# First full raw-semaphore kernel for two gated graph layers, a decay-weighted neighbour sum and two residual layer norms

A Trainium2 kernel in raw Bass, reviewed for correctness before it was run.

## The reference

~~~python
import numpy as np
import jax
import jax.numpy as jnp
def _softmax(x, axis=-1):
    return jax.nn.softmax(x, axis=axis)
def _gelu(x):
    return jax.nn.gelu(x, approximate=True)
def _silu(x):
    return jax.nn.silu(x)
def _sigmoid(x):
    return jax.nn.sigmoid(x)
def _layernorm(x, axis=-1, eps=1e-5):
    m = jnp.mean(x, axis=axis, keepdims=True)
    v = jnp.var(x, axis=axis, keepdims=True)
    return (x - m) / jnp.sqrt(v + eps)
def _scatter_add(tgt, idx, src, axis=0):
    return tgt.at[idx].add(src)
def _segment_sum(src, seg, n):
    return jax.ops.segment_sum(src, seg, n)
kernel_name = 'mk_adj_resnorm_d2_adj_64_ac3c1c'
def setup_inputs(seed: int = 0):
    np.random.seed(seed)
    _w = jnp.asarray
    def _rec_inputs():
        import jax
        import jax.numpy as jnp
        _gk = jax.random.key(seed)
        x = 0.0002141 + 1 * jax.random.normal(jax.random.fold_in(_gk, 1), (4096, 64), jnp.float32)
        _w = (1.0 + jnp.arange(4096, dtype=jnp.float32)) ** -0.5
        _w = _w / _w.mean()
        _pij = jnp.clip(0.000976562 * _w[:, None] * _w[None, :], 0.0, 1.0)
        _a = jax.random.uniform(jax.random.fold_in(_gk, 2), (4096, 4096)) < _pij
        _a = jnp.logical_or(_a, jnp.eye(4096, dtype=bool))
        _af = _a.astype(jnp.float32)
        _af = _af * jax.random.uniform(jax.random.fold_in(_gk, 3), (4096, 4096), jnp.float32, 0.05, 1)
        adj = _af
        return x, adj
    x, adj = _rec_inputs()
    def _L0_gnn_setup():
        import jax, jax.numpy as jnp
        import numpy as np
        N, D = (12288, 64)
        def _ggc(x, adj, W, wih, whh, bih, bhh):
            m = adj @ (x @ W)
            gi = m @ wih.T + bih
            gh = x @ whh.T + bhh
            i_r, i_z, i_n = jnp.split(gi, 3, axis=-1)
            h_r, h_z, h_n = jnp.split(gh, 3, axis=-1)
            r = jax.nn.sigmoid(i_r + h_r)
            z = jax.nn.sigmoid(i_z + h_z)
            n = jnp.tanh(i_n + r * h_n)
            return (1.0 - z) * n + z * x
        key = jax.random.key(seed)
        ks = jax.random.split(key, 8)
        s = 1.0 / np.sqrt(D)
        return {'x': jax.random.normal(ks[0], (N, D), jnp.float32), 'adj': jax.random.uniform(ks[1], (N, N), jnp.float32), 'W1': jax.random.normal(ks[2], (D, D), jnp.float32) * s, 'wih1': jax.random.normal(ks[3], (3 * D, D), jnp.float32) * s, 'whh1': jax.random.normal(ks[4], (3 * D, D), jnp.float32) * s, 'bih1': jnp.zeros((3 * D,), jnp.float32), 'bhh1': jnp.zeros((3 * D,), jnp.float32), 'W2': jax.random.normal(ks[5], (D, D), jnp.float32) * s, 'wih2': jax.random.normal(ks[6], (3 * D, D), jnp.float32) * s, 'whh2': jax.random.normal(ks[7], (3 * D, D), jnp.float32) * s, 'bih2': jnp.zeros((3 * D,), jnp.float32), 'bhh2': jnp.zeros((3 * D,), jnp.float32)}
    _L0_gnn_all = _L0_gnn_setup()
    _L0_gnn_in = {k: v for k, v in _L0_gnn_all.items() if k in ('W1', 'wih1', 'whh1', 'bih1', 'bhh1', 'W2', 'wih2', 'whh2', 'bih2', 'bhh2', )}
    del _L0_gnn_all
    def _L1_gnn_setup():
        import jax, jax.numpy as jnp
        import numpy as np
        N, D_IN, D_OUT = (8192, 64, 64)
        MAX_NEIGH = 100
        DECAY = 0.5
        key = jax.random.key(seed)
        k1, k2, k3, k4 = jax.random.split(key, 4)
        stdv = 1.0 / np.sqrt(D_OUT)
        inputs = {'input': jax.random.normal(k1, (N, D_IN), dtype=jnp.float32), 'adj': jax.random.randint(k2, (N, N), 0, 2).astype(jnp.float32), 'weight': jax.random.uniform(k3, (D_IN, D_OUT), minval=-stdv, maxval=stdv, dtype=jnp.float32), 'bias': jax.random.uniform(k4, (D_OUT,), minval=-stdv, maxval=stdv, dtype=jnp.float32)}
        return inputs
    _L1_gnn_all = _L1_gnn_setup()
    _L1_gnn_in = {k: v for k, v in _L1_gnn_all.items() if k in ('weight', 'bias', )}
    del _L1_gnn_all
    return {
        "x": x,
        "adj": adj,
        "L0_gnn_W1": _L0_gnn_in["W1"],
        "L0_gnn_wih1": _L0_gnn_in["wih1"],
        "L0_gnn_whh1": _L0_gnn_in["whh1"],
        "L0_gnn_bih1": _L0_gnn_in["bih1"],
        "L0_gnn_bhh1": _L0_gnn_in["bhh1"],
        "L0_gnn_W2": _L0_gnn_in["W2"],
        "L0_gnn_wih2": _L0_gnn_in["wih2"],
        "L0_gnn_whh2": _L0_gnn_in["whh2"],
        "L0_gnn_bih2": _L0_gnn_in["bih2"],
        "L0_gnn_bhh2": _L0_gnn_in["bhh2"],
        "L1_gnn_weight": _L1_gnn_in["weight"],
        "L1_gnn_bias": _L1_gnn_in["bias"],
    }
def reference(x, adj, L0_gnn_W1, L0_gnn_wih1, L0_gnn_whh1, L0_gnn_bih1, L0_gnn_bhh1, L0_gnn_W2, L0_gnn_wih2, L0_gnn_whh2, L0_gnn_bih2, L0_gnn_bhh2, L1_gnn_weight, L1_gnn_bias):
    import jax
    import jax.numpy as jnp
    def _L0_gnn_ref(x, adj, W1, wih1, whh1, bih1, bhh1, W2, wih2, whh2, bih2, bhh2):
        import jax, jax.numpy as jnp
        import numpy as np
        N, D = (12288, 64)
        def _ggc(x, adj, W, wih, whh, bih, bhh):
            m = adj @ (x @ W)
            gi = m @ wih.T + bih
            gh = x @ whh.T + bhh
            i_r, i_z, i_n = jnp.split(gi, 3, axis=-1)
            h_r, h_z, h_n = jnp.split(gh, 3, axis=-1)
            r = jax.nn.sigmoid(i_r + h_r)
            z = jax.nn.sigmoid(i_z + h_z)
            n = jnp.tanh(i_n + r * h_n)
            return (1.0 - z) * n + z * x
        h = jax.nn.relu(_ggc(x, adj, W1, wih1, whh1, bih1, bhh1))
        return jax.nn.relu(_ggc(h, adj, W2, wih2, whh2, bih2, bhh2))
    def _L1_gnn_ref(input, adj, weight, bias):
        import jax, jax.numpy as jnp
        import numpy as np
        N, D_IN, D_OUT = (8192, 64, 64)
        MAX_NEIGH = 100
        DECAY = 0.5
        support = input @ weight
        mask = (adj != 0).astype(support.dtype)
        rank = jnp.cumsum(mask, axis=1)
        deg = rank[:, -1:]
        k = jnp.minimum(deg, float(MAX_NEIGH))
        pos = rank - (deg - k)
        w = mask * jnp.where(pos > 0, DECAY ** (k - pos), 0.0)
        out = w @ support + bias
        return out
    x = _layernorm(x + _L0_gnn_ref(x, adj, L0_gnn_W1, L0_gnn_wih1, L0_gnn_whh1, L0_gnn_bih1, L0_gnn_bhh1, L0_gnn_W2, L0_gnn_wih2, L0_gnn_whh2, L0_gnn_bih2, L0_gnn_bhh2), axis=-1)
    x = _layernorm(x + _L1_gnn_ref(x, adj, L1_gnn_weight, L1_gnn_bias), axis=-1)
    return x
_drawn_inputs = setup_inputs
def setup_inputs(seed=0):
    import zlib
    import numpy as np
    out = dict(_drawn_inputs(seed))
    spreads = {'L0_gnn_bih1': (0.0, 0.391),
     'L0_gnn_bhh1': (0.0, 0.636),
     'L0_gnn_bih2': (0.0, 0.1),
     'L0_gnn_bhh2': (0.0, 0.377)}
    factors = {}
    for name, (base, spread) in spreads.items():
        noise = np.random.default_rng([zlib.crc32(name.encode()), seed]).standard_normal(out[name].shape)
        drawn = base * np.exp(spread * noise) if base else spread * noise
        out[name] = jnp.asarray(drawn.astype(out[name].dtype))
    for name, factor in factors.items():
        out[name] = (out[name] * factor).astype(out[name].dtype)
    return out
~~~

## The kernel

A first version; none has passed the check yet.

The kernel streams the transposed adjacency twice, in 512-row chunks, using hand-placed semaphores on all engines. Pass 1 computes the first gated layer. It also turns each nonzero into a one-byte exponent code derived from the count of later neighbours, so the decay weights stay in SBUF. Pass 2 computes the second gated layer and the first norm, then expands the codes into bf16 powers of two and multiplies them with an fp16 high/low split of the scaled support. The tail turns the accumulated sums back to node order, adds residual and bias, normalises, and stores through a two-slot output buffer.

~~~python
from contextlib import ExitStack
import concourse.bass as bass
from concourse import mybir
F32 = mybir.dt.float32
BF16 = mybir.dt.bfloat16
F16 = mybir.dt.float16
U8 = mybir.dt.uint8
U16 = mybir.dt.uint16
I32 = mybir.dt.int32
ALU = mybir.AluOpType
ACT = mybir.ActivationFunctionType
AX_X = mybir.AxisListType.X
P = 128
N = 4096
D = 64
CW = 512
NCH = N // CW
KT = CW // P
NT = N // P
NP = NT // 2
PW = 2 * CW
SLOTS = 8
RING = 4
NEIGH = 100
BIG = 128
CODE_SHIFT = 27
EXP_ONE = 1 << 23
EPS = 1e-5
RSUMS = 2 * (NP - 1)
Q_GATES, Q_SIG, Q_T, Q_TANH, Q_H, Q_RELU = 1, 1, 2, 3, 4, 5
Q_NODE, Q_NODE_OUT = 6, 7
Q_X1T, Q_SUP, Q_SPLIT = 9, 10, 10
Q_STATE = 15
BLOCKS_LAG1 = {12: 0, 13: 1, 14: 2, 15: 3}
BLOCKS_LAG2 = {0: 4, 2: 5, 3: 6, 4: 7}
def build(nc, adj_t, x_t, x, w1, w2, wih1_t, whh1_t, wih2_t, whh2_t, bih1, bhh1, bih2, bhh2,
          weight_t, bias, out, h_dram):
    with ExitStack() as ctx:
        def sb(name, shape, dt):
            return ctx.enter_context(nc.sbuf_tensor(name, shape, dt))
        def sem(name):
            return ctx.enter_context(nc.semaphore(name))
        codes = sb("codes", [P, NCH * NT * CW], U8)
        x_t_sb = codes[0:D, (NCH - 1) * NT * CW:].bitcast(F32)
        stream = sb("stream", [P, SLOTS, PW], F32)
        s_in = sb("s_in", [P, NT * D], F32)
        x1b = s_in
        s_mid = sb("s_mid", [P, NT * D], F32)
        shared = sb("shared", [P, NCH * CW], F32)
        out_acc = shared[:, :]
        masks = shared[:, 0:RING * CW].bitcast(BF16)
        rsums = shared[:, RING * CW:2 * RING * CW].bitcast(BF16)
        wexp = sb("wexp", [P, 2, KT * CW], BF16)
        mx = sb("mx", [P, CW], F32)
        m_high_t = sb("m_high_t", [P, CW], F32)
        m_high = m_high_t[0:D, :]
        t_n = m_high_t[D:P, :]
        rz = sb("rz", [P, CW], F32)
        x1_t_n = sb("x1_t_n", [P, CW], F32)
        x1_t = x1_t_n[0:D, :]
        n_g = x1_t_n[D:P, :]
        h_c = sb("h_c", [P, CW], F32)
        x_n = sb("x_n", [P, KT, D], F32)
        y = sb("y", [P, KT, D], F32)
        sq = sb("sq", [P, KT, D], F32)
        x1 = sb("x1", [P, KT, D], F32)
        o_n = sb("o_n", [P, 2, KT, D], F32)
        stat = sb("stat", [P, 5, KT], F32)
        mhalf = sb("mhalf", [P, KT], F32)
        sup = sb("sup", [P, KT, 2, D], F16)
        w_rz = [sb(f"w_rz{i}", [P, P], F32) for i in range(2)]
        w_n = [sb(f"w_n{i}", [P, P], F32) for i in range(2)]
        w12 = sb("w12", [P, D], F32)
        b_i = sb("b_i", [P, 2], F32)
        b_h = sb("b_h", [P, 2], F32)
        b_rz = sb("b_rz", [P, 2], F32)
        b_n = sb("b_n", [P, 2], F32)
        w_t = sb("w_t", [P, D], F32)
        w_max = sb("w_max", [P, 4], F32)
        diag_s = sb("diag_s", [P, D], F32)
        unscale = sb("unscale", [P, D], F32)
        w_s = sb("w_s", [D, D], F32)
        bias_b = sb("bias_b", [P, KT, D], F32)
        ident = sb("ident", [P, P], F32)
        ident2 = sb("ident2", [P, D], F32)
        tri = sb("tri", [P, P], BF16)
        ones = sb("ones", [P, P], BF16)
        code_bias = sb("code_bias", [P, 1], F32)
        bank = [ctx.enter_context(nc.psum_tensor(f"bank{i}", [P, CW], F32)) for i in range(4)]
        m_acc, rz_ps, n_ps, node_ps = bank
        wide = [ctx.enter_context(nc.psum_tensor(f"wide{i}", [P, PW], F32)) for i in range(2)]
        cnt = wide
        out_ps = [wide[0][:, 0:CW], wide[1][:, 0:CW]]
        x_loaded = sem("x_loaded")
        consts_loaded = sem("consts_loaded")
        adj_in = [sem(f"adj_in{i}") for i in range(SLOTS)]
        pair_used = sem("pair_used")
        mask_made = sem("mask_made")
        rsum_made = sem("rsum_made")
        cnt_done = sem("cnt_done")
        codes_made = sem("codes_made")
        xw_done = sem("xw_done")
        xw_copied = sem("xw_copied")
        high_copied = sem("high_copied")
        low_copied = sem("low_copied")
        m_ready = sem("m_ready")
        state_in = sem("state_in")
        gates_done = sem("gates_done")
        rz_made = sem("rz_made")
        t_made = sem("t_made")
        n_made = sem("n_made")
        d_made = sem("d_made")
        h_made = sem("h_made")
        h_stored = sem("h_stored")
        node_done = sem("node_done")
        s_mid_made = sem("s_mid_made")
        x_n_in = sem("x_n_in")
        y_made = sem("y_made")
        stats = sem("stats")
        var_made = sem("var_made")
        rstd_made = sem("rstd_made")
        x1_made = sem("x1_made")
        x1b_made = sem("x1b_made")
        x1t_done = sem("x1t_done")
        x1t_copied = sem("x1t_copied")
        sup_done = sem("sup_done")
        sup_high = sem("sup_high")
        sup_made = sem("sup_made")
        wexp_made = sem("wexp_made")
        block_done = sem("block_done")
        acc_zeroed = sem("acc_zeroed")
        acc_added = sem("acc_added")
        turned = sem("turned")
        o_made = sem("o_made")
        out_stored = sem("out_stored")
        set_pool = sem("set_pool")
        set_dve = sem("set_dve")
        scale_made = sem("scale_made")
        set_pe = sem("set_pe")
        w_s_made = sem("w_s_made")
        LAYER_CONSTS = 16
        NODE_USES = NCH - 1
        block = ctx.enter_context(nc.Block())
        @block.sync
        def _(sp):
            def load(n, q, src, freed):
                if freed is not None:
                    sp.wait_ge(pair_used, freed)
                    if n == 1:
                        sp.wait_ge(mask_made, freed)
                sp.dma_start(stream[:, q % SLOTS, :], src).then_inc(adj_in[q % SLOTS], 16)
            def state(g, src):
                if g is not None:
                    sp.wait_ge(d_made, g)
                sp.dma_start(mx[D:P, :], src).then_inc(state_in, 16)
            def pass1(ic, first):
                for q in range(NP):
                    if q == Q_STATE:
                        state(None if first else 3 * ic - 2, x_t[:, bass.ts(ic, CW)])
                    load(1, q, adj_t[ic, NP - 1 - q],
                         None if first and q < SLOTS else ic * NP + q - SLOTS + 1)
            def pass2(ic, first):
                for q in range(NP):
                    if q == Q_STATE:
                        sp.wait_ge(h_stored, 16 * (ic + 1))
                        state(3 * (NCH + ic) - 2, h_dram[:, bass.ts(ic, CW)])
                        if not first:
                            sp.wait_ge(y_made, ic)
                        sp.dma_start(x_n[:, :, :], x[ic]).then_inc(x_n_in, 16)
                    load(1 if first and q < SLOTS else 2, q, adj_t[ic, q],
                         (NCH + ic) * NP + q - SLOTS + 1)
            pass1(0, True)
            with sp.Fori(1, NCH) as ic:
                pass1(ic, False)
            pass2(0, True)
            with sp.Fori(1, NCH) as ic:
                pass2(ic, False)
            for b in range(NCH):
                sp.wait_ge(o_made, b + 1)
                sp.dma_start(out[b], o_n[:, b % 2, :, :]).then_inc(out_stored, 16)
            sp.wait_ge(out_stored, 16 * NCH)
            sp.wait_ge(h_stored, 16 * NCH)
        @block.tensor
        def _(pe):
            pe.wait_ge(x_loaded, 32)
            targets = [rz_ps[:, :], n_ps[:, :], node_ps[:, :], cnt[0][:, 0:CW], cnt[0][:, CW:PW],
                       cnt[1][:, 0:CW], cnt[1][:, CW:PW]]
            for u in range(NCH):
                c = NCH - 1 - u
                if u == 7:
                    pe.wait_ge(xw_copied, 1)
                for k in range(KT):
                    last = nc.tensor.matmul(targets[u % 7][:, k * D:(k + 1) * D],
                                            x_t_sb[:, (c * KT + k) * P:(c * KT + k + 1) * P],
                                            w12[0:D, :], start=True, stop=True)
                last.then_inc(xw_done, 1)
            def product(ic, q, pair, s, npass):
                if q % SLOTS == q:
                    pe.wait_ge(adj_in[q % SLOTS], 16 * ((ic + npass * NCH) * (NP // SLOTS) + 1))
                else:
                    pe.wait_ge(adj_in[q % SLOTS], 16 * ((ic + npass * NCH) * (NP // SLOTS) + 2))
                for u in range(2):
                    t = 2 * pair + u
                    last = nc.tensor.matmul(m_acc[D * u:D * (u + 1), :], s[:, t * D:(t + 1) * D],
                                            stream[:, q % SLOTS, u * CW:(u + 1) * CW],
                                            start=(q == 0), stop=(q == NP - 1))
                last.then_inc(pair_used, 1)
            def counts(ic, q, early):
                pe.wait_ge(mask_made, ic * NP + q + 1)
                if not early:
                    pe.wait_ge(codes_made, ic * NP + q - 1)
                r = q % RING
                m = [masks[:, r * PW + u * CW:r * PW + (u + 1) * CW] for u in range(2)]
                s = [rsums[:, r * PW + u * CW:r * PW + (u + 1) * CW] for u in range(2)]
                c = cnt[q % 2]
                nc.tensor.matmul(c[:, CW:PW], tri[:, :], m[1], start=True, stop=(q == 0))
                nc.tensor.matmul(c[:, 0:CW], tri[:, :], m[0], start=True, stop=False)
                if q == 0:
                    nc.tensor.matmul(c[:, 0:CW], ones[:, :], m[1], start=False, stop=True)\
                        .then_inc(cnt_done, 1)
                    return
                pe.wait_ge(rsum_made, ic * RSUMS + 2 * q)
                nc.tensor.matmul(c[:, CW:PW], ones[:, :], s[1], start=False, stop=True)
                nc.tensor.matmul(c[:, 0:CW], ones[:, :], s[0], start=False, stop=True)\
                    .then_inc(cnt_done, 1)
            def gates(g, layer, first):
                pe.wait_ge(m_ready, g + 1)
                pe.wait_ge(state_in, 16 * (g + 1))
                if not first:
                    pe.wait_ge(h_made, g)
                nc.tensor.matmul(rz_ps[:, :], w_rz[layer][:, :], mx[:, :], start=True, stop=True)
                nc.tensor.matmul(n_ps[:, :], w_n[layer][:, :], mx[:, :], start=True, stop=True)\
                    .then_inc(gates_done, 1)
            def node(g, layer, first, freed):
                pe.wait_ge(h_made, g + 1)
                if not first:
                    pe.wait_ge(*freed)
                rhs = (w12, ident2)[layer][D:P, :]
                for k in range(KT):
                    last = nc.tensor.matmul(node_ps[:, k * D:(k + 1) * D],
                                            h_c[D:P, k * P:(k + 1) * P], rhs, start=True, stop=True)
                last.then_inc(node_done, 1)
            def x1_turn(c):
                pe.wait_ge(x1_made, c + 1)
                for k in range(KT):
                    last = nc.tensor.matmul(node_ps[0:D, k * P:(k + 1) * P], x1[:, k, :],
                                            ident[:, :], start=True, stop=True)
                last.then_inc(x1t_done, 1)
            def support(c):
                pe.wait_ge(x1t_copied, c + 1)
                for k in range(KT):
                    last = nc.tensor.matmul(node_ps[:, k * D:(k + 1) * D],
                                            x1_t[:, k * P:(k + 1) * P], w_s[:, :],
                                            start=True, stop=True)
                last.then_inc(sup_done, 1)
            def product_block(c, b, early=False):
                if b == 0:
                    pe.wait_ge(sup_made, c + 1)
                pe.wait_ge(wexp_made, c * NCH + b + 1)
                if not early:
                    pe.wait_ge(acc_added, c * NCH + b - 1)
                for k in range(KT):
                    last = nc.tensor.matmul(out_ps[b % 2], sup[:, k, :, :],
                                            wexp[:, b % 2, k * CW:(k + 1) * CW],
                                            start=(k == 0), stop=(k == KT - 1))
                last.then_inc(block_done, 1)
            def m_acc_free(g):
                pe.wait_ge(high_copied, g)
                pe.wait_ge(low_copied, g)
            def pass1(ic, first, second=False):
                for q in range(NP):
                    if q > 0:
                        product(ic, q, NP - 1 - q, s_in, 0)
                        counts(ic, q - 1, first and q < 3)
                    elif first:
                        product(ic, q, NP - 1 - q, s_in, 0)
                    else:
                        counts(ic - 1, NP - 1, False)
                        m_acc_free(ic)
                        product(ic, q, NP - 1 - q, s_in, 0)
                    if not first:
                        if q == Q_GATES:
                            gates(ic - 1, 0, second)
                        if q == Q_NODE:
                            node(ic - 1, 0, second, (s_mid_made, ic - 1))
            pe.wait_ge(scale_made, 1)
            pe.wait_ge(xw_copied, 3)
            nc.tensor.matmul(node_ps[0:D, 0:D], w_t[0:D, :], diag_s[0:D, :], start=True, stop=True)\
                .then_inc(set_pe, 1)
            pe.wait_ge(xw_copied, NCH)
            pe.wait_ge(set_pool, 6)
            pass1(0, True)
            pe.wait_ge(w_s_made, 1)
            pass1(1, False, True)
            with pe.Fori(2, NCH) as ic:
                pass1(ic, False)
            def pass2(ic, deferred):
                for q in range(NP):
                    if q == 0:
                        if deferred == 0:
                            counts(NCH - 1, NP - 1, False)
                        m_acc_free(NCH + ic)
                    if deferred == 0 and q == 0:
                        pe.wait_ge(s_mid_made, NCH - 1)
                    if deferred == 0 and q == NP - KT // 2:
                        pe.wait_ge(s_mid_made, NCH)
                    product(ic, q, q, s_mid, 1)
                    if q == Q_GATES:
                        gates(NCH + ic - 1, 1 if deferred else 0, False)
                    if q == Q_NODE:
                        if deferred == 0:
                            node(NCH - 1, 0, False, (s_mid_made, NCH - 1))
                        else:
                            node(NCH + ic - 1, 1, deferred == 1, (sup_made, ic - 1))
                    if deferred:
                        if q == Q_X1T:
                            x1_turn(ic - 1)
                        if q == Q_SUP:
                            support(ic - 1)
                        if q in BLOCKS_LAG1:
                            product_block(ic - 1, BLOCKS_LAG1[q], deferred == 1 and BLOCKS_LAG1[q] < 2)
                    if deferred == 2 and q in BLOCKS_LAG2:
                        product_block(ic - 2, BLOCKS_LAG2[q])
            pass2(0, 0)
            pe.wait_ge(s_mid_made, NCH)
            pass2(1, 1)
            with pe.Fori(2, NCH) as ic:
                pass2(ic, 2)
            gates(2 * NCH - 1, 1, False)
            for b in sorted(BLOCKS_LAG2.values()):
                product_block(NCH - 2, b)
            node(2 * NCH - 1, 1, False, (sup_made, NCH - 1))
            x1_turn(NCH - 1)
            support(NCH - 1)
            def turn(b):
                pe.wait_ge(acc_added, (NCH - 1) * NCH + b + 1)
                if b >= 2:
                    pe.wait_ge(y_made, NCH + b - 1)
                for k in range(KT):
                    last = nc.tensor.matmul((rz_ps, n_ps)[b % 2][:, k * D:(k + 1) * D],
                                            out_acc[:, b * CW + k * P:b * CW + (k + 1) * P],
                                            unscale[:, :], start=True, stop=True)
                last.then_inc(turned, 1)
            for b in range(NCH):
                product_block(NCH - 1, b)
                if b > 0:
                    turn(b - 1)
            turn(NCH - 1)
        @block.scalar
        def _(act):
            act.dma_start(x_t_sb, x_t).then_inc(x_loaded, 16)
            act.dma_start(w12[0:D, :], w1).then_inc(x_loaded, 16)
            act.dma_start(w12[D:P, :], w2).then_inc(consts_loaded, 16)
            for half in range(2):
                act.dma_start(w_t[half * D:(half + 1) * D, :], weight_t).then_inc(consts_loaded, 16)
            act.wait_ge(set_pool, 2)
            for i, (wih, whh, bi, bh) in enumerate(((wih1_t, whh1_t, bih1, bhh1),
                                                    (wih2_t, whh2_t, bih2, bhh2))):
                act.dma_start(w_rz[i][0:D, :], wih[:, 0:P]).then_inc(consts_loaded, 16)
                act.dma_start(w_rz[i][D:P, :], whh[:, 0:P]).then_inc(consts_loaded, 16)
                act.dma_start(w_n[i][0:D, D:P], wih[:, P:3 * D]).then_inc(consts_loaded, 16)
                act.dma_start(w_n[i][D:P, 0:D], whh[:, P:3 * D]).then_inc(consts_loaded, 16)
                act.dma_start(b_i[:, i:i + 1], bi[0:P, :]).then_inc(consts_loaded, 16)
                act.dma_start(b_h[:, i:i + 1], bh[0:P, :]).then_inc(consts_loaded, 16)
                act.dma_start(b_n[0:D, i:i + 1], bh[P:3 * D, :]).then_inc(consts_loaded, 16)
                act.dma_start(b_n[D:P, i:i + 1], bi[P:3 * D, :]).then_inc(consts_loaded, 16)
            act.dma_start(bias_b[:, :, :], bias).then_inc(consts_loaded, 16)
            def code(ic, q):
                act.wait_ge(cnt_done, ic * NP + q + 1)
                at = (NP - 1 - q) * PW
                nc.scalar.activation(codes[:, bass.ds(ic * (NT * CW) + at, PW)], cnt[q % 2][:, :],
                                     ACT.Relu, bias=code_bias[:, :]).then_inc(codes_made, 1)
            def high(g, first):
                act.wait_ge(pair_used, (g + 1) * NP)
                if not first:
                    act.wait_ge(m_ready, g)
                nc.scalar.activation(m_high, m_acc[D:P, :], ACT.Copy).then_inc(high_copied, 1)
            def sigmoids(g, layer, first):
                act.wait_ge(gates_done, g + 1)
                if not first:
                    act.wait_ge(d_made, 3 * g)
                nc.scalar.activation(rz[:, :], rz_ps[:, :], ACT.Sigmoid,
                                     bias=b_rz[:, layer:layer + 1]).then_inc(rz_made, 1)
            def tanh(g, layer):
                act.wait_ge(t_made, 2 * (g + 1))
                nc.scalar.activation(n_g, t_n, ACT.Tanh,
                                     bias=b_n[D:P, layer:layer + 1]).then_inc(n_made, 1)
            def relu(g, first, stored=None, store_to=None):
                act.wait_ge(d_made, 3 * (g + 1))
                if not first:
                    act.wait_ge(node_done, g)
                if stored is not None:
                    act.wait_ge(h_stored, stored)
                nc.scalar.activation(h_c[D:P, :], t_n, ACT.Relu).then_inc(h_made, 1)
                if store_to is not None:
                    act.wait_ge(h_made, g + 1)
                    act.dma_start(store_to, h_c[D:P, :]).then_inc(h_stored, 16)
            def x1_turned(c):
                act.wait_ge(x1t_done, c + 1)
                nc.scalar.activation(x1_t, node_ps[0:D, :], ACT.Copy).then_inc(x1t_copied, 1)
            def split_high(c, first):
                act.wait_ge(sup_done, c + 1)
                if not first:
                    act.wait_ge(block_done, c * NCH)
                nc.scalar.activation(sup[:, :, 0, :],
                                     node_ps[:, 0:KT * D].rearrange("p (k d) -> p k d", d=D),
                                     ACT.Copy).then_inc(sup_high, 1)
            def expand(c, b, early=False):
                if not early:
                    act.wait_ge(block_done, c * NCH + b - 1)
                at = b * NT * CW
                nc.scalar.activation(wexp[:, b % 2, :].bitcast(U16),
                                     codes[:, bass.ds(c * (KT * CW) + at, KT * CW)], ACT.Copy,
                                     scale=float(P)).then_inc(wexp_made, 1)
            act.wait_ge(set_pool, 7)
            act.wait_ge(set_dve, 4)
            def pass1(ic, first, second=False):
                for q in range(NP):
                    if not first and q == 0:
                        high(ic - 1, second)
                        code(ic - 1, NP - 1)
                    if q > 0:
                        code(ic, q - 1)
                    if not first:
                        if q == Q_SIG:
                            sigmoids(ic - 1, 0, second)
                        if q == Q_TANH:
                            tanh(ic - 1, 0)
                        if q == Q_RELU:
                            relu(ic - 1, second, None if second else 16 * (ic - 1),
                                 h_dram[:, bass.ts(ic - 1, CW)])
            pass1(0, True)
            pass1(1, False, True)
            with act.Fori(2, NCH) as ic:
                pass1(ic, False)
            def pass2(ic, deferred):
                g = NCH + ic - 1
                layer = 1 if deferred else 0
                ahead1 = {q - 1: b for q, b in BLOCKS_LAG1.items()}
                ahead2 = {q - 1: b for q, b in BLOCKS_LAG2.items() if q}
                for q in range(NP):
                    if q == 0:
                        high(g, False)
                        if deferred == 0:
                            code(NCH - 1, NP - 1)
                        if deferred == 2:
                            expand(ic - 2, BLOCKS_LAG2[0])
                    if q == Q_SIG:
                        sigmoids(g, layer, False)
                    if q == Q_TANH:
                        tanh(g, layer)
                    if q == Q_RELU:
                        if deferred == 0:
                            relu(g, False, 16 * (NCH - 1), h_dram[:, bass.ts(NCH - 1, CW)])
                        else:
                            relu(g, False, 16 * NCH if deferred == 1 else None)
                    if deferred:
                        if q == Q_X1T:
                            x1_turned(ic - 1)
                        if q == Q_SPLIT:
                            split_high(ic - 1, deferred == 1)
                        if q in ahead1:
                            expand(ic - 1, ahead1[q], deferred == 1 and ahead1[q] < 2)
                    if deferred == 2 and q in ahead2:
                        expand(ic - 2, ahead2[q])
            pass2(0, 0)
            pass2(1, 1)
            with act.Fori(2, NCH) as ic:
                pass2(ic, 2)
            g = 2 * NCH - 1
            high(g, False)
            expand(NCH - 2, 4)
            sigmoids(g, 1, False)
            expand(NCH - 2, 5)
            tanh(g, 1)
            expand(NCH - 2, 6)
            relu(g, False)
            expand(NCH - 2, 7)
            x1_turned(NCH - 1)
            split_high(NCH - 1, False)
            for b in range(NCH):
                expand(NCH - 1, b)
        @block.gpsimd
        def _(pool):
            for i in range(2):
                nc.gpsimd.memset(w_n[i][:, :], 0.0).then_inc(set_pool, 1)
            nc.gpsimd.memset(ident[:, :], 0.0).then_inc(set_pool, 1)
            nc.gpsimd.memset(tri[:, :], -1.0).then_inc(set_pool, 1)
            nc.gpsimd.memset(ones[:, :], -1.0).then_inc(set_pool, 1)
            pool.wait_ge(set_pool, 5)
            nc.gpsimd.affine_select(out=tri[:, :], in_=tri[:, :], compare_op=ALU.is_gt, fill=0.0,
                                    base=0, pattern=[[-1, P]], channel_multiplier=1)
            nc.gpsimd.affine_select(out=tri[:, :], in_=tri[:, :], compare_op=ALU.not_equal,
                                    fill=float(BIG), base=0, pattern=[[-1, P]],
                                    channel_multiplier=1).then_inc(set_pool, 1)
            nc.gpsimd.memset(code_bias[:, :], float(NEIGH - BIG)).then_inc(set_pool, 1)
            nc.gpsimd.affine_select(out=ident[:, :], in_=ident[:, :], compare_op=ALU.not_equal,
                                    fill=1.0, base=0, pattern=[[-1, P]],
                                    channel_multiplier=1).then_inc(set_pool, 1)
            nc.gpsimd.memset(mhalf[:, :], -0.5).then_inc(set_pool, 1)
            pool.wait_ge(cnt_done, NCH * NP)
            pool.wait_ge(rsum_made, NCH * RSUMS)
            nc.gpsimd.memset(out_acc, 0.0).then_inc(acc_zeroed, 1)
            def rstd(c):
                pool.wait_ge(var_made, c + 1)
                nc.gpsimd.tensor_tensor(stat[:, 4, :], stat[:, 3, :], mhalf[:, :], ALU.pow)\
                    .then_inc(rstd_made, 1)
            def add_bias(c):
                pool.wait_ge(x1_made, c + 1)
                nc.gpsimd.tensor_tensor(
                    x1b[:, bass.ts(c, KT * D)].rearrange("p (k d) -> p k d", d=D),
                    x1[:, :, :], bias_b[:, :, :], ALU.add).then_inc(x1b_made, 1)
            pool.wait_ge(pair_used, NCH * NP)
            with pool.Fori(0, NCH) as c:
                rstd(c)
                add_bias(c)
            for b in range(NCH):
                rstd(NCH + b)
        @block.vector
        def _(dve):
            def xw_copy(u):
                c = NCH - 1 - u
                dve.wait_ge(xw_done, u + 1)
                src = [rz_ps[:, 0:KT * D], n_ps[:, 0:KT * D], node_ps[:, 0:KT * D],
                       cnt[0][:, 0:KT * D], cnt[0][:, CW:CW + KT * D],
                       cnt[1][:, 0:KT * D], cnt[1][:, CW:CW + KT * D]][u % 7]
                nc.vector.tensor_copy(s_in[:, c * KT * D:(c + 1) * KT * D], src)\
                    .then_inc(xw_copied, 1)
            for u in range(NCH):
                xw_copy(u)
            dve.wait_ge(consts_loaded, 16 * 20)
            nc.vector.tensor_reduce(w_max[:, 0:1], w_t[:, :], AX_X, ALU.max,
                                    apply_absolute_value=True).then_inc(set_dve, 1)
            dve.wait_ge(set_dve, 1)
            nc.vector.tensor_scalar(w_max[:, 1:2], w_max[:, 0:1], 2.0 ** -100, None, ALU.max)\
                .then_inc(set_dve, 1)
            dve.wait_ge(set_dve, 2)
            nc.vector.tensor_scalar(w_max[:, 2:3].bitcast(I32), w_max[:, 1:2].bitcast(I32),
                                    0x7F800000, None, ALU.bitwise_and).then_inc(set_dve, 1)
            nc.vector.tensor_tensor(b_rz[:, :], b_i[:, :], b_h[:, :], ALU.add).then_inc(set_dve, 1)
            dve.wait_ge(set_dve, 3)
            nc.vector.tensor_scalar(w_max[:, 3:4].bitcast(I32), w_max[:, 2:3].bitcast(I32), -1.0,
                                    254.0 * EXP_ONE, ALU.mult, ALU.add).then_inc(set_dve, 1)
            dve.wait_ge(set_pool, 8)
            nc.vector.tensor_copy(ident2[0:D, :], ident[0:D, 0:D]).then_inc(set_dve, 1)
            nc.vector.tensor_copy(ident2[D:P, :], ident[D:P, D:P]).then_inc(set_dve, 1)
            dve.wait_ge(set_dve, 7)
            nc.vector.tensor_scalar(diag_s[:, :], ident2[:, :], w_max[:, 3:4], 2.0 ** 8,
                                    ALU.mult, ALU.mult).then_inc(scale_made, 1)
            nc.vector.tensor_scalar(unscale[:, :], ident2[:, :], w_max[:, 2:3],
                                    2.0 ** (CODE_SHIFT - 8), ALU.mult, ALU.mult).then_inc(set_dve, 1)
            def mask_and_sums(ic, q, early):
                r, g = q % RING, ic * NP + q
                if q < SLOTS:
                    dve.wait_ge(adj_in[q], 16 * (ic * (NP // SLOTS) + 1))
                else:
                    dve.wait_ge(adj_in[q - SLOTS], 16 * (ic * (NP // SLOTS) + 2))
                if not early:
                    dve.wait_ge(cnt_done, g - RING + 1)
                nc.vector.tensor_scalar(masks[:, r * PW:(r + 1) * PW], stream[:, q % SLOTS, :],
                                        0.0, None, ALU.not_equal).then_inc(mask_made, 1)
                if q == 0:
                    return
                b = (q - 1) % RING
                m_before = [masks[:, b * PW + u * CW:b * PW + (u + 1) * CW] for u in range(2)]
                s_before = rsums[:, b * PW:b * PW + CW] if q > 1 else m_before[1]
                s = [rsums[:, r * PW + u * CW:r * PW + (u + 1) * CW] for u in range(2)]
                if q > 1:
                    dve.wait_ge(rsum_made, ic * RSUMS + 2 * (q - 1))
                else:
                    dve.wait_ge(mask_made, g)
                nc.vector.tensor_tensor(s[1], s_before, m_before[0], ALU.add).then_inc(rsum_made, 1)
                dve.wait_ge(rsum_made, ic * RSUMS + 2 * q - 1)
                dve.wait_ge(mask_made, g + 1)
                nc.vector.tensor_tensor(s[0], s[1], masks[:, r * PW + CW:(r + 1) * PW], ALU.add)\
                    .then_inc(rsum_made, 1)
            def low(g, first):
                dve.wait_ge(pair_used, (g + 1) * NP)
                if not first:
                    dve.wait_ge(gates_done, g)
                nc.vector.tensor_copy(mx[0:D, :], m_acc[0:D, :]).then_inc(low_copied, 1)
            def add_halves(g):
                dve.wait_ge(low_copied, g + 1)
                dve.wait_ge(high_copied, g + 1)
                nc.vector.tensor_tensor(mx[0:D, :], mx[0:D, :], m_high, ALU.add)\
                    .then_inc(m_ready, 1)
            def n_input(g, layer, first):
                dve.wait_ge(rz_made, g + 1)
                if not first:
                    dve.wait_ge(h_made, g)
                nc.vector.scalar_tensor_tensor(t_n, n_ps[0:D, :], b_n[0:D, layer:layer + 1],
                                               rz[0:D, :], ALU.add, ALU.mult).then_inc(t_made, 1)
                dve.wait_ge(t_made, 2 * g + 1)
                nc.vector.tensor_tensor(t_n, t_n, n_ps[D:P, :], ALU.add)\
                    .then_inc(t_made, 1)
            def new_h(g):
                dve.wait_ge(n_made, g + 1)
                nc.vector.tensor_tensor(t_n, mx[D:P, :], n_g, ALU.subtract)\
                    .then_inc(d_made, 1)
                dve.wait_ge(d_made, 3 * g + 1)
                nc.vector.tensor_tensor(t_n, t_n, rz[D:P, :], ALU.mult)\
                    .then_inc(d_made, 1)
                dve.wait_ge(d_made, 3 * g + 2)
                nc.vector.tensor_tensor(t_n, t_n, n_g, ALU.add)\
                    .then_inc(d_made, 1)
            def to_s_mid(c):
                dve.wait_ge(node_done, c + 1)
                nc.vector.tensor_copy(s_mid[:, bass.ts(c, KT * D)], node_ps[:, 0:KT * D])\
                    .then_inc(s_mid_made, 1)
            def pass1(ic, first, second=False):
                for q in range(NP):
                    if not first and q == 0:
                        low(ic - 1, second)
                    mask_and_sums(ic, q, first and q < RING)
                    if not first:
                        if q == 0:
                            add_halves(ic - 1)
                        if q == Q_T:
                            n_input(ic - 1, 0, second)
                        if q == Q_H:
                            new_h(ic - 1)
                        if q == Q_NODE_OUT:
                            to_s_mid(ic - 1)
            dve.wait_ge(set_pe, 1)
            nc.vector.tensor_copy(w_s[:, :], node_ps[0:D, 0:D]).then_inc(w_s_made, 1)
            pass1(0, True)
            pass1(1, False, True)
            with dve.Fori(2, NCH) as ic:
                pass1(ic, False)
            def norm(n, into, free):
                nc.vector.tensor_reduce(stat[:, 0, :], y[:, :, :], AX_X, ALU.add).then_inc(stats, 1)
                dve.wait_ge(stats, 5 * n + 1)
                nc.vector.tensor_scalar(stat[:, 1, :], stat[:, 0, :], -1.0 / D, None, ALU.mult)\
                    .then_inc(stats, 1)
                dve.wait_ge(stats, 5 * n + 2)
                nc.vector.tensor_tensor(y[:, :, :], y[:, :, :],
                                        stat[:, 1, :].unsqueeze(2).to_broadcast([P, KT, D]),
                                        ALU.add).then_inc(stats, 1)
                dve.wait_ge(stats, 5 * n + 3)
                nc.vector.tensor_tensor(sq[:, :, :], y[:, :, :], y[:, :, :], ALU.mult)\
                    .then_inc(stats, 1)
                dve.wait_ge(stats, 5 * n + 4)
                nc.vector.tensor_reduce(stat[:, 2, :], sq[:, :, :], AX_X, ALU.add).then_inc(stats, 1)
                dve.wait_ge(stats, 5 * n + 5)
                nc.vector.tensor_scalar(stat[:, 3, :], stat[:, 2, :], 1.0 / D, EPS,
                                        ALU.mult, ALU.add).then_inc(var_made, 1)
                dve.wait_ge(rstd_made, n + 1)
                if free is not None:
                    dve.wait_ge(*free)
                return nc.vector.tensor_tensor(into, y[:, :, :],
                                               stat[:, 4, :].unsqueeze(2).to_broadcast([P, KT, D]),
                                               ALU.mult)
            def norm1(c, first):
                dve.wait_ge(node_done, NCH + c + 1)
                dve.wait_ge(x_n_in, 16 * (c + 1))
                nc.vector.tensor_tensor(y[:, :, :],
                                        node_ps[:, 0:KT * D].rearrange("p (k d) -> p k d", d=D),
                                        x_n[:, :, :], ALU.add).then_inc(y_made, 1)
                dve.wait_ge(y_made, c + 1)
                if not first:
                    dve.wait_ge(x1t_done, c)
                norm(c, x1[:, :, :], None if first else (x1b_made, c)).then_inc(x1_made, 1)
            def split_low(c):
                dve.wait_ge(sup_high, c + 1)
                nc.vector.tensor_tensor(sup[:, :, 1, :],
                                        node_ps[:, 0:KT * D].rearrange("p (k d) -> p k d", d=D),
                                        sup[:, :, 0, :], ALU.subtract).then_inc(sup_made, 1)
            def accumulate(c, b):
                dve.wait_ge(block_done, c * NCH + b + 1)
                at = out_acc[:, b * CW:(b + 1) * CW]
                nc.vector.tensor_tensor(at, out_ps[b % 2], at, ALU.add).then_inc(acc_added, 1)
            def pass2(ic, deferred):
                g = NCH + ic - 1
                layer = 1 if deferred else 0
                for q in range(NP):
                    if q == 0:
                        low(g, False)
                        add_halves(g)
                    if q == Q_T:
                        n_input(g, layer, False)
                    if q == Q_H:
                        new_h(g)
                    if q == Q_NODE_OUT:
                        if deferred:
                            norm1(ic - 1, deferred == 1)
                        else:
                            to_s_mid(NCH - 1)
                    if deferred and q == Q_SPLIT:
                        split_low(ic - 1)
                    if deferred == 2 and q in BLOCKS_LAG2:
                        accumulate(ic - 2, BLOCKS_LAG2[q])
                    if deferred and q in BLOCKS_LAG1:
                        if deferred == 1 and BLOCKS_LAG1[q] == 0:
                            dve.wait_ge(acc_zeroed, 1)
                        accumulate(ic - 1, BLOCKS_LAG1[q])
            pass2(0, 0)
            pass2(1, 1)
            with dve.Fori(2, NCH) as ic:
                pass2(ic, 2)
            g = 2 * NCH - 1
            low(g, False)
            add_halves(g)
            accumulate(NCH - 2, 4)
            n_input(g, 1, False)
            accumulate(NCH - 2, 5)
            new_h(g)
            accumulate(NCH - 2, 6)
            accumulate(NCH - 2, 7)
            norm1(NCH - 1, False)
            split_low(NCH - 1)
            def finish(b):
                dve.wait_ge(turned, b + 1)
                dve.wait_ge(x1b_made, NCH)
                nc.vector.tensor_tensor(
                    y[:, :, :], (rz_ps, n_ps)[b % 2][:, 0:KT * D].rearrange("p (k d) -> p k d", d=D),
                    x1b[:, b * KT * D:(b + 1) * KT * D].rearrange("p (k d) -> p k d", d=D),
                    ALU.add).then_inc(y_made, 1)
                dve.wait_ge(y_made, NCH + b + 1)
                norm(NCH + b, o_n[:, b % 2, :, :], None if b < 2 else (out_stored, 16 * (b - 1)))\
                    .then_inc(o_made, 1)
            for b in range(NCH):
                accumulate(NCH - 1, b)
                if b > 0:
                    finish(b - 1)
            finish(NCH - 1)
def kernel(x, adj, L0_gnn_W1, L0_gnn_wih1, L0_gnn_whh1, L0_gnn_bih1, L0_gnn_bhh1, L0_gnn_W2,
           L0_gnn_wih2, L0_gnn_whh2, L0_gnn_bih2, L0_gnn_bhh2, L1_gnn_weight, L1_gnn_bias):
    import numpy as np
    import concourse.bacc as bacc
    from concourse.bass_utils import run_bass_kernel_spmd
    adj_t = np.ascontiguousarray(
        np.asarray(adj).reshape(NCH, CW, NP, 2, P).transpose(0, 2, 4, 3, 1)).reshape(NCH, NP, P, PW)
    arrays = {
        "adj_t": adj_t,
        "x_t": np.ascontiguousarray(np.asarray(x).T),
        "x": np.ascontiguousarray(x),
        "w1": np.ascontiguousarray(L0_gnn_W1),
        "w2": np.ascontiguousarray(L0_gnn_W2),
        "wih1_t": np.ascontiguousarray(np.asarray(L0_gnn_wih1).T),
        "whh1_t": np.ascontiguousarray(np.asarray(L0_gnn_whh1).T),
        "wih2_t": np.ascontiguousarray(np.asarray(L0_gnn_wih2).T),
        "whh2_t": np.ascontiguousarray(np.asarray(L0_gnn_whh2).T),
        "bih1": np.ascontiguousarray(L0_gnn_bih1).reshape(3 * D, 1),
        "bhh1": np.ascontiguousarray(L0_gnn_bhh1).reshape(3 * D, 1),
        "bih2": np.ascontiguousarray(L0_gnn_bih2).reshape(3 * D, 1),
        "bhh2": np.ascontiguousarray(L0_gnn_bhh2).reshape(3 * D, 1),
        "weight_t": np.ascontiguousarray(np.asarray(L1_gnn_weight).T),
        "bias": np.ascontiguousarray(L1_gnn_bias).reshape(1, D),
    }
    nc = bacc.Bacc("TRN2", target_bir_lowering=False, num_devices=1, dynamic_dma_scratch_size=1024)
    aps = {name: nc.dram_tensor(f"in_{name}", a.shape, mybir.dt.from_np(a.dtype),
                                kind="ExternalInput").ap() for name, a in arrays.items()}
    out = nc.dram_tensor("out_nodes", (N, D), F32, kind="ExternalOutput").ap()
    h_dram = nc.dram_tensor("h_dram", (D, N), F32, kind="Internal").ap()
    aps["x"] = aps["x"].rearrange("(c k p) d -> c p k d", k=KT, p=P)
    aps["bias"] = aps["bias"].unsqueeze(1).to_broadcast([P, KT, D])
    build(nc, out=out.rearrange("(c k p) d -> c p k d", k=KT, p=P), h_dram=h_dram, **aps)
    r = run_bass_kernel_spmd(nc, [{f"in_{name}": a for name, a in arrays.items()}], core_ids=[0])
    return r.results[0]["out_nodes"]
~~~

## The check

The check is the build for the chip, then a run in the instruction-level simulator with its race detector on. The run must end, and the outputs must be finite and agree with the reference within bounds. The ways it can end:

A. it passes
B. a data race: two accesses to the same memory (SBUF, PSUM or DRAM) that nothing orders, a PSUM bank conflict among them
C. a semaphore race: a wait that different increments can meet, or an increment or clear that is not ordered with a wait and can change what the wait sees
D. deadlock or hang: instructions wait on each other for ever, whether the build finds the cycle, the simulator stops, or the run times out
E. NaN or inf turns up in an output or on the way
F. wrong values: finite, but they differ from the reference by more than the check allows
G. a read of memory that was never written or still holds another tile's data, or an access out of bounds
H. the build refuses the kernel: no space, an operand or instruction that the hardware rules do not allow, or a check of the builder such as low-precision accumulation
I. the chip stops the program with an error

## The review, before the run

**Space.** The SBUF tensors total about 228,160 bytes per partition with small ones rounded to 32 bytes. With the 1,024-byte scratch this stays under 229,376, though only 192 bytes remain for builder constants. PSUM is four single banks plus two double banks, exactly eight.

**Stream.** Each slot has its own `adj_in[i]`, used twice per chunk, and thresholds `16*(2*ic+1)` and `16*(2*ic+2)` match. A reload waits for `pair_used`, and for `mask_made` where pass 1 data is replaced. Safe.

**Counts and codes.**
- `tri` gives 128 on the diagonal and -1 for later columns. `relu(cnt-28)` is 100 minus the later neighbours, and zero for unmasked entries.
- `code << 7` read as bf16 is 2^(code-127), which `unscale` corrects with 2^19 against the 2^8 in `diag_s`.
- The scaled support is bounded by 8·16·256 = 32768, so fp16 holds it.
- Mask ring: `cnt_done >= g-3`. Count banks: `codes_made >= G-1`. There are 30 row sums per chunk. All agree.

**PSUM.**
- `m_acc` is read by ScalarE on partitions 64–127 and VectorE on 0–63, which are different quadrants. `m_acc_free` guards the next group.
- `node_ps` passes through node, norm, turn, support and split, ordered by `s_mid_made`, `x1_made`, `x1t_copied`, `sup_high` and `sup_made`.
- `wide` changes from counts to `out_ps` only after `wexp_made`, which follows the last `code` on ScalarE.

**Aliases.** `x_t_sb` lies in code chunk 7 and is read long before that chunk is written. `out_acc` is zeroed after `cnt_done` 128 and `rsum_made` 240. `x1b` reuses `s_in` after `pair_used` 128.

**Gates.** Weight layout, bias halves and partition shifts agree with the reference. `d_made` counts three per chunk, and `3*ic-2` is the last read of the state rows.

**Progress.** Walking pass 1, the three forms of pass 2 and the tail finds no cycle. Block order is (c,4..7), then (c+1,0..3), on TensorE, ScalarE and VectorE alike.

**Other DMA semaphores.**
- `x_loaded` and `consts_loaded` are waited at their totals, 32 and 320.
- `state_in` and `x_n_in` have one transfer in flight.
- Each `h_dram` store follows a wait for the previous one. Safe.

**Doubtful: Pool setup.** The two `affine_select` calls on `tri` have no wait between them. `mhalf` is later read by Pool without a wait on its increment. Both are elementwise on the same partitions, so each Pool core reads only its own writes. A strict detector could still object.

**Least trusted: the output ring.** `o_n` has two slots but only one semaphore, `out_stored`. SP runs `sp.wait_ge(o_made, b + 1)` and then the store, with no wait for the previous store. Before rewriting a slot, VectorE waits `(out_stored, 16 * (b - 1))`.

Take b = 2. `o_made` is already 2, so stores 0 and 1 may both be in flight and up to 32 increments are possible. VectorE waits for 16 and takes that to mean store 0 has finished reading `o_n[:, 0]`. Eight increments from each store also make 16.

The Trainium skill's page "DMA: Bandwidth & Descriptors" says a transfer's engines finish independently, that completion is not FIFO per issuing engine, and that each in-flight slot needs its own semaphore. Being on one SP queue is therefore no defence.

The same holds for b = 3 to 7. Store b-1 is issued after `o_made` reaches b, while store b-2 need not be complete. `adj_in` uses a semaphore per slot for the same situation, but this ring does not. The norm arithmetic usually gives store 0 time to land, so values would probably be right. The ordering is nevertheless unproved, and a detector that asks which increments can meet a wait will object. Two semaphores indexed by `b % 2` would close it.

Chances: A 27%, B 14%, C 43%, D 3%, E 1%, F 3%, G 1%, H 7%, I 1%.

Forecast: C

## The result

The version failed with a data race.

~~~text
RaceCondition: Single-core race (core 0)
READ(tri) without proper synchronization with prior op WRITE(tri) which is Pool instruction #11, but this READ is only synchronized with Pool instructions through #9.
Prior Instruction I-1982 :  PL TensorScalarAffineSelect wait:S[set_pool]>=5 out=[dt.bfloat16@tri_set:[[128, 128], [1, 128]]] in=[R[Pool_zero], dt.bfloat16@tri_set:[[128, 128], [1, 128]]] base=0 pattern=[[-1, 128]] channel_multiplier=1 compare_op=AluOpType.is_gt fill_value=nan 
Current Instruction I-1983 :  PL TensorScalarAffineSelect out=[dt.bfloat16@tri_set:[[128, 128], [1, 128]]] in=[R[Pool_val_1124073472_1984], dt.bfloat16@tri_set:[[128, 128], [1, 128]]] base=0 pattern=[[-1, 128]] channel_multiplier=1 compare_op=AluOpType.not_equal fill_value=nan  update:S[set_pool]++1
~~~

## The repair

A later version passed the same check. Against the failing version:

~~~diff
--- before.py
+++ after.py
@@ -30,7 +30,6 @@
 Q_GATES, Q_SIG, Q_T, Q_TANH, Q_H, Q_RELU = 1, 1, 2, 3, 4, 5
 Q_NODE, Q_NODE_OUT = 6, 7
 Q_X1T, Q_SUP, Q_SPLIT = 9, 10, 10
-Q_STATE = 15
 BLOCKS_LAG1 = {12: 0, 13: 1, 14: 2, 15: 3}
 BLOCKS_LAG2 = {0: 4, 2: 5, 3: 6, 4: 7}
 def build(nc, adj_t, x_t, x, w1, w2, wih1_t, whh1_t, wih2_t, whh2_t, bih1, bhh1, bih2, bhh2,
@@ -132,22 +131,21 @@
         acc_added = sem("acc_added")
         turned = sem("turned")
         o_made = sem("o_made")
-        out_stored = sem("out_stored")
+        out_stored = [sem(f"out_stored{i}") for i in range(2)]
         set_pool = sem("set_pool")
         set_dve = sem("set_dve")
         scale_made = sem("scale_made")
         set_pe = sem("set_pe")
         w_s_made = sem("w_s_made")
-        LAYER_CONSTS = 16
-        NODE_USES = NCH - 1
+        SET_POOL = 10
         block = ctx.enter_context(nc.Block())
         @block.sync
         def _(sp):
-            def load(n, q, src, freed):
-                if freed is not None:
-                    sp.wait_ge(pair_used, freed)
-                    if n == 1:
-                        sp.wait_ge(mask_made, freed)
+            def slot_free(freed, with_mask):
+                sp.wait_ge(pair_used, freed)
+                if with_mask:
+                    sp.wait_ge(mask_made, freed)
+            def load(q, src):
                 sp.dma_start(stream[:, q % SLOTS, :], src).then_inc(adj_in[q % SLOTS], 16)
             def state(g, src):
                 if g is not None:
@@ -155,20 +153,21 @@
                 sp.dma_start(mx[D:P, :], src).then_inc(state_in, 16)
             def pass1(ic, first):
                 for q in range(NP):
-                    if q == Q_STATE:
+                    if not first or q >= SLOTS:
+                        slot_free(ic * NP + q - SLOTS + 1, True)
+                    if q == NP - 1:
                         state(None if first else 3 * ic - 2, x_t[:, bass.ts(ic, CW)])
-                    load(1, q, adj_t[ic, NP - 1 - q],
-                         None if first and q < SLOTS else ic * NP + q - SLOTS + 1)
+                    load(q, adj_t[ic, NP - 1 - q])
             def pass2(ic, first):
                 for q in range(NP):
-                    if q == Q_STATE:
+                    slot_free((NCH + ic) * NP + q - SLOTS + 1, first and q < SLOTS)
+                    if q == NP - 1:
                         sp.wait_ge(h_stored, 16 * (ic + 1))
                         state(3 * (NCH + ic) - 2, h_dram[:, bass.ts(ic, CW)])
                         if not first:
                             sp.wait_ge(y_made, ic)
                         sp.dma_start(x_n[:, :, :], x[ic]).then_inc(x_n_in, 16)
-                    load(1 if first and q < SLOTS else 2, q, adj_t[ic, q],
-                         (NCH + ic) * NP + q - SLOTS + 1)
+                    load(q, adj_t[ic, q])
             pass1(0, True)
             with sp.Fori(1, NCH) as ic:
                 pass1(ic, False)
@@ -177,8 +176,9 @@
                 pass2(ic, False)
             for b in range(NCH):
                 sp.wait_ge(o_made, b + 1)
-                sp.dma_start(out[b], o_n[:, b % 2, :, :]).then_inc(out_stored, 16)
-            sp.wait_ge(out_stored, 16 * NCH)
+                sp.dma_start(out[b], o_n[:, b % 2, :, :]).then_inc(out_stored[b % 2], 16)
+            for i in range(2):
+                sp.wait_ge(out_stored[i], 16 * (NCH // 2))
             sp.wait_ge(h_stored, 16 * NCH)
         @block.tensor
         def _(pe):
@@ -288,7 +288,7 @@
             nc.tensor.matmul(node_ps[0:D, 0:D], w_t[0:D, :], diag_s[0:D, :], start=True, stop=True)\
                 .then_inc(set_pe, 1)
             pe.wait_ge(xw_copied, NCH)
-            pe.wait_ge(set_pool, 6)
+            pe.wait_ge(set_pool, SET_POOL)
             pass1(0, True)
             pe.wait_ge(w_s_made, 1)
             pass1(1, False, True)
@@ -412,7 +412,7 @@
                 nc.scalar.activation(wexp[:, b % 2, :].bitcast(U16),
                                      codes[:, bass.ds(c * (KT * CW) + at, KT * CW)], ACT.Copy,
                                      scale=float(P)).then_inc(wexp_made, 1)
-            act.wait_ge(set_pool, 7)
+            act.wait_ge(set_pool, SET_POOL)
             act.wait_ge(set_dve, 4)
             def pass1(ic, first, second=False):
                 for q in range(NP):
@@ -487,17 +487,19 @@
             nc.gpsimd.memset(ident[:, :], 0.0).then_inc(set_pool, 1)
             nc.gpsimd.memset(tri[:, :], -1.0).then_inc(set_pool, 1)
             nc.gpsimd.memset(ones[:, :], -1.0).then_inc(set_pool, 1)
-            pool.wait_ge(set_pool, 5)
-            nc.gpsimd.affine_select(out=tri[:, :], in_=tri[:, :], compare_op=ALU.is_gt, fill=0.0,
-                                    base=0, pattern=[[-1, P]], channel_multiplier=1)
-            nc.gpsimd.affine_select(out=tri[:, :], in_=tri[:, :], compare_op=ALU.not_equal,
-                                    fill=float(BIG), base=0, pattern=[[-1, P]],
-                                    channel_multiplier=1).then_inc(set_pool, 1)
             nc.gpsimd.memset(code_bias[:, :], float(NEIGH - BIG)).then_inc(set_pool, 1)
+            nc.gpsimd.memset(mhalf[:, :], -0.5).then_inc(set_pool, 1)
+            pool.wait_ge(set_pool, 7)
             nc.gpsimd.affine_select(out=ident[:, :], in_=ident[:, :], compare_op=ALU.not_equal,
                                     fill=1.0, base=0, pattern=[[-1, P]],
                                     channel_multiplier=1).then_inc(set_pool, 1)
-            nc.gpsimd.memset(mhalf[:, :], -0.5).then_inc(set_pool, 1)
+            nc.gpsimd.affine_select(out=tri[:, :], in_=tri[:, :], compare_op=ALU.is_gt, fill=0.0,
+                                    base=0, pattern=[[-1, P]], channel_multiplier=1)\
+                .then_inc(set_pool, 1)
+            pool.wait_ge(set_pool, 9)
+            nc.gpsimd.affine_select(out=tri[:, :], in_=tri[:, :], compare_op=ALU.not_equal,
+                                    fill=float(BIG), base=0, pattern=[[-1, P]],
+                                    channel_multiplier=1).then_inc(set_pool, SET_POOL - 9)
             pool.wait_ge(cnt_done, NCH * NP)
             pool.wait_ge(rsum_made, NCH * RSUMS)
             nc.gpsimd.memset(out_acc, 0.0).then_inc(acc_zeroed, 1)
@@ -541,7 +543,7 @@
             dve.wait_ge(set_dve, 3)
             nc.vector.tensor_scalar(w_max[:, 3:4].bitcast(I32), w_max[:, 2:3].bitcast(I32), -1.0,
                                     254.0 * EXP_ONE, ALU.mult, ALU.add).then_inc(set_dve, 1)
-            dve.wait_ge(set_pool, 8)
+            dve.wait_ge(set_pool, SET_POOL)
             nc.vector.tensor_copy(ident2[0:D, :], ident[0:D, 0:D]).then_inc(set_dve, 1)
             nc.vector.tensor_copy(ident2[D:P, :], ident[D:P, D:P]).then_inc(set_dve, 1)
             dve.wait_ge(set_dve, 7)
@@ -711,12 +713,14 @@
             def finish(b):
                 dve.wait_ge(turned, b + 1)
                 dve.wait_ge(x1b_made, NCH)
+                if b > 0:
+                    dve.wait_ge(o_made, b)
                 nc.vector.tensor_tensor(
                     y[:, :, :], (rz_ps, n_ps)[b % 2][:, 0:KT * D].rearrange("p (k d) -> p k d", d=D),
                     x1b[:, b * KT * D:(b + 1) * KT * D].rearrange("p (k d) -> p k d", d=D),
                     ALU.add).then_inc(y_made, 1)
                 dve.wait_ge(y_made, NCH + b + 1)
-                norm(NCH + b, o_n[:, b % 2, :, :], None if b < 2 else (out_stored, 16 * (b - 1)))\
+                norm(NCH + b, o_n[:, b % 2, :, :], None if b < 2 else (out_stored[b % 2], 16 * (b // 2)))\
                     .then_inc(o_made, 1)
             for b in range(NCH):
                 accumulate(NCH - 1, b)
~~~

## Which parts matter

Each of these was run through the same check:

- the repair without its part at lines 291 to 415 (from `pe.wait_ge(set_pool, 6)`) of the failing version: passed the check
- the repair without its part at lines 490 to 500 (from `pool.wait_ge(set_pool, 5)`) of the failing version: failed with a data race, as before

## Why

The fault is in the Pool setup, where `tri` is built by two selects, each working in place on the same tile:

- `nc.gpsimd.affine_select(out=tri[:, :], in_=tri[:, :], compare_op=ALU.is_gt, fill=0.0, ...)` zeroes the diagonal and everything to its right.
- The next call, with `compare_op=ALU.not_equal` and `fill=float(BIG)`, reads that result and puts 128 on the diagonal.

The second select therefore depends on the first through SBUF. The first carries no `then_inc`, so no wait before the second could name its completion. The last wait before both is `pool.wait_ge(set_pool, 5)`, and it covers only the five memsets.

The tool message matches this. The prior instruction carries `wait:S[set_pool]>=5`, has `compare_op=AluOpType.is_gt` and shows no update. The current one has `compare_op=AluOpType.not_equal`, no wait, and `update:S[set_pool]++1`. Its operand register name holds 1124073472, which is 0x43000000, or 128.0 in fp32: the `BIG` fill. The report says the read is ordered after Pool instructions "through #9" while the write is #11. Those numbers do not match a plain count of the source calls, so they are left at that. The detector does not accept program order on one engine as ordering a read after a write.

The part of the repair at lines 490 to 500 removes the fault. All seven memsets now come first, followed by `pool.wait_ge(set_pool, 7)`. The `ident` select makes the count 8. The first `tri` select now increments, making 9. `pool.wait_ge(set_pool, 9)` then stands before the second `tri` select, which makes 10. Only Pool increments `set_pool`, and only nine increments are issued before that wait, so 9 can be reached only once the first `tri` select has completed. This is a real ordering and not merely a way to quiet the detector. The run of the repair without this part failed with a data race as before, so the part is necessary.

In that run the nine remaining increments could never meet the raised waits of `SET_POOL`, which is 10. It stopped at the race, so that hang was not run.

The part at lines 291 to 415 raises the TensorE and ScalarE waits to `SET_POOL`. The repair passed without it, so it is not needed. The code explains why. TensorE already waits for `scale_made`, which VectorE makes only after its own `set_pool` wait. In the new order ScalarE's old wait of 7 covers all seven memsets, `code_bias` among them.

The VectorE wait, raised from 8 to `SET_POOL`, is what that explanation for TensorE rests on, and it was not run apart. The remaining changes have nothing to do with this message: `out_stored` split in two, the extra `dve.wait_ge(o_made, b)` in `finish`, the reordered slot waits in the loads, and the dropped names. None of them was run apart, and the part at 490 to 500 was not run alone. The evidence therefore does not settle whether the single `out_stored`, or any other place, would have been reported once this race was gone. The same holds for `mhalf`, which the failing version writes after the wait and later reads on Pool without waiting for its increment. The repair puts that memset under the wait of 7.

## On a chip

Harm on a chip is not shown. The Trainium skill's page "GPSIMD Engine Reference" reports stale reads when a Pool instruction reads partitions that a different core wrote in the preceding one, whereas both selects here cover the same 128 partitions, so each core would read its own writes. The page does not say whether a core's writes have landed before its own next read; if they had not, entries of `tri` right of the diagonal could stay at -1 and spoil the counts.

## The review in hindsight

The review named the exact cause and then chose another letter. It wrote that "The two `affine_select` calls on `tri` have no wait between them" and set this aside with "each Pool core reads only its own writes. A strict detector could still object." That is an argument about the chip, while the check runs a race detector. The forecast leaned, without checking, on partition ownership counting as ordering, and gave a data race only 14%.

The code pointed the other way. Many other dependent pairs on one engine wait on their own semaphore: `pool.wait_ge(set_pool, 5)` after the memsets, `dve.wait_ge(set_dve, 1)` between two VectorE setup steps, `dve.wait_ge(stats, 5 * n + 1)` in the norm. The first `tri` select was an exception, with no increment at all. It also sits in setup, long before the output ring, so it would be met first.

The argument about `out_stored` was sound as a reading: two stores in flight share a count. The repair did split that semaphore, but no run shows the check objecting to it.

## What to carry to other kernels

In a kernel with hand-placed semaphores, list each instruction that reads what an earlier instruction on the same engine wrote, in-place chains in setup code included, and find the increment and the wait that join the two. A writer without `then_inc` whose result is read by the very next instruction on its own engine is a suspect by itself, because no wait placed between the two can cover it. The detector here judged declared ordering, so an argument that the hardware keeps lanes or cores apart did not answer it. When several places are doubtful, weigh the one that runs first, since a run that stops at one failure shows nothing of the later ones.
